# A change to a kernel

A Trainium2 kernel in raw Bass. Each change is traced through the code before it is run; then its result is given, and at the end why.

## The inputs

From the reference program:

~~~python
kernel_name = 'mk_xattn_ffn_d1_seqx_r8_1ece05'
~~~

The reference program's inputs, by name, type and shape:

~~~text
x: float32 [16, 256, 128]
ctx_768: float32 [16, 64, 96]
L0_xattn_Wq: float32 [128, 128]
L0_xattn_bq: float32 [128]
L0_xattn_Wk: float32 [96, 128]
L0_xattn_bk: float32 [128]
L0_xattn_Wv: float32 [96, 128]
L0_xattn_bv: float32 [128]
L0_xattn_Wo: float32 [128, 128]
L0_xattn_bo: float32 [128]
L0_ffn_gate_w: float32 [64, 128]
L0_ffn_gate_bias: float32 [64]
L0_ffn_eg_w: float32 [64, 64, 128]
L0_ffn_eu_w: float32 [64, 64, 128]
L0_ffn_ed_w: float32 [64, 128, 64]
L0_ffn_sg_w: float32 [128, 128]
L0_ffn_su_w: float32 [128, 128]
L0_ffn_sd_w: float32 [128, 128]
~~~

## The kernel

This version passes the check below. Parts that the changes do not touch are left out, as marked.

~~~python
from contextlib import ExitStack
import numpy as np
import concourse.bass as bass
from concourse import mybir
F32 = mybir.dt.float32
BF16 = mybir.dt.bfloat16
I32 = mybir.dt.int32
U32 = mybir.dt.uint32
ALU = mybir.AluOpType
ACT = mybir.ActivationFunctionType
AX = mybir.AxisListType
P = 128
B = 16
TPB = 2
TOK = TPB * P
KV = 64
D = 128
DC = 96
NH = 16
DH = D // NH
HP = NH // 2
VW = 32
PARTS = 3
BIAS_STEPS = 1 + PARTS ** 2
RG = 4
HR = NH // RG
CHUNK = 2 * TOK
E = 64
INTER = 64
G = 8
TOPK = 6
QUAD = 4
SLOTS = 4
YS_SLOTS = 4
U = P // 2
MOST_OPENED = TOK // U
HALVES = P // U
PAGES = (2 * E + B * TOK * TOPK // U) // HALVES
SPLIT = B - 4
SPLIT_UNITS = E + SPLIT * TOK * TOPK // U
NQ = PAGES // QUAD
OLD_PAGES = SPLIT_UNITS // HALVES
NEW_PAGES = PAGES - OLD_PAGES
HELD = E // (HALVES * QUAD)
SPLIT_QUAD = SPLIT_UNITS // HALVES // QUAD
UNIT_TILES = (SPLIT_UNITS - E + P - 1) // P
CODES = HALVES * P // (HALVES * QUAD)
FILL = B * TOK * TOPK // P // B
OLD_FILLS = 1 + OLD_PAGES // FILL
FILLS = OLD_FILLS + 1 + NEW_PAGES // FILL
FIRST_SUM = (E // HALVES + FILL) // QUAD + 4
STORE_BEHIND = SLOTS + 2
FIRST_STORE = FIRST_SUM + 2 * TPB + STORE_BEHIND
GATHERS_A_QUAD = TOPK // 2
FIRST_BEAT = FIRST_SUM - 6
LANDED_AT = FIRST_SUM - 3
MOST_A_QUAD = 4
SHARED_FIRST = 2
CODES_AT = 2
SHARED_AT = FIRST_SUM - 3
SCALE = 1.0 / float(np.sqrt(DH))
EPS = 1e-5
BIG = 3.0e38
TAKEN = -1.0e38
ROUTE_STEPS = 18
PLACE_STEPS = 19
VBUFS = 3
X_PIECES = ((0, 1), (1, 2), (2, 4), (4, 8), (8, 12), (12, 16))
CTX_PIECES = ((0, 1), (1, 2), (2, 6), (6, 16))
UPFRONT = 5
MADE = 9
XN2_SLOTS = 6
A_BATCH = TPB * TOPK
SENT_A_TURN = 10
HELD_BACK = 5
def build(nc, x, ctx_cols, wq, bq, wk, bk, wv, bv, wo, bo, gate_cols, gate_bias, expert_gu, expert_d, shared_gu, shared_d, out, old_pages, new_pages, old_results, new_results):
    with ExitStack() as ctx:
        def sb(name, shape, dt=F32):
            return ctx.enter_context(nc.sbuf_tensor(name, shape, dt))
        def ps(name, cols):
            return ctx.enter_context(nc.psum_tensor(name, [P, cols], F32))
        def sem(name):
            return ctx.enter_context(nc.semaphore(name))
        bank_s = ps("bank_s", RG * CHUNK)
        bank_q = ps("bank_q", 512)
        bank_o = ps("bank_o", 512)
        bank_r = ps("bank_r", 512)
        bank_w = ps("bank_w", 512)
# ... lines 89 to 97 left out
        xb = sb("xb", [P, B * TPB, D])
        ident = sb("ident", [P, P])
        before = sb("before", [P, P])
# ... lines 101 to 111 left out
        wo_s = sb("wo_s", [D, D])
# ... lines 113 to 120 left out
        bias_h = sb("bias_h", [P, TPB * D], BF16)
        row_h = sb("row_h", [P, P], BF16)
# ... lines 123 to 134 left out
        st2 = sb("st2", [P, TPB, 6])
# ... lines 136 to 146 left out
        o_t = sb("o_t", [P, TOK])
# ... lines 148 to 210 left out
        st1_done, mv1_done, st2_done, mv2_done = sem("st1_done"), sem("mv1_done"), sem("st2_done"), sem("mv2_done")
# ... lines 212 to 220 left out
        wo_done, x2_done = sem("wo_done"), sem("x2_done")
# ... lines 222 to 240 left out
        def line(ap):
            return ap.rearrange("(a n) -> a n", a=1)
        def col(ap):
            return ap.rearrange("(p a) -> p a", a=1)
        def pages_before(b):
            return (E if b < SPLIT else 2 * E) // HALVES + FILL * (b + 1)
        def quads_before(b):
            return pages_before(b) // QUAD
        def fills_before(b):
            if b < SPLIT:
                return 1 + (pages_before(b) - OLD_PAGES % FILL + FILL - 1) // FILL
            return OLD_FILLS + 1 + (pages_before(b) - OLD_PAGES - NEW_PAGES % FILL + FILL - 1) // FILL
        def quad_in(both, q):
            new = q >= SPLIT_QUAD
            at = q - SPLIT_QUAD if new else q
            return both[new][at:at + 1, :, :, :]
        def held(q):
            for start in (0, SPLIT_QUAD):
                if start <= q < start + HELD:
                    return HALVES * QUAD * (q - start)
            return None
        def read_before(q):
            return sum(held(i) is None for i in range(q))
        def code_of(q, half):
            n = q - HELD if q < SPLIT_QUAD else UNIT_TILES * (CODES // HALVES) + q - SPLIT_QUAD - HELD
            return codes[0:1, HALVES * n + half:HALVES * n + half + 1]
        def shared_of(q):
            b, odd = divmod(q - SHARED_AT, 2)
            b += SHARED_FIRST
            return (b, odd) if SHARED_FIRST <= b < B else (None, None)
        def on(n):
            return 0 <= n < B
        def norms(b):
            return slice(0 if on(b + 3) else TPB, 2 * TPB if on(b - 2) else TPB)
        def any_norm(b):
            return on(b + 3) or on(b - 2)
        FIRST_BODY, BODIES_END = -3, B + 3
        def filling(b):
            return 1 <= b <= 2
        block = ctx.enter_context(nc.Block())
        @block.sync
        def _(sp):
            def load_x(i):
                part = slice(TPB * X_PIECES[i][0], TPB * X_PIECES[i][1])
                sp.dma_start(xb[:, part, :], x_v[:, part, :]).then_inc(x_in[i], 16)
            def load_ctx(i):
                part = slice(CTX_PIECES[i][0], CTX_PIECES[i][1])
                sp.dma_start(ctx_t[:, part, :], ctx_cols[:, part, :]).then_inc(ctx_in[i], 16)
            def load_experts(w):
                part = slice(4 * w, 4 * w + 4)
                sp.dma_start(w_gu[:, part, :], expert_gu[:, part, :]).then_inc(experts_in, 16)
                sp.dma_start(w_d[0:INTER, part, :], expert_d[:, part, :]).then_inc(experts_in, 16)
                last = w == B - 1
                sp.dma_start(w_d[INTER:2 * INTER, 4 * w:4 * w + 4 - last, :], expert_d[:, 4 * w + 1:4 * w + 5 - last, :]).then_inc(experts_in, 16)
                if last:
                    sp.dma_start(w_d[INTER:2 * INTER, E - 1:E, :], expert_d[:, 0:1, :]).then_inc(experts_in, 16)
            def prefill(k):
                new = k >= OLD_FILLS
                pages, i = (new_pages, k - OLD_FILLS) if new else (old_pages, k)
                first = (NEW_PAGES if new else OLD_PAGES) % FILL
                start = 0 if i == 0 else (first + (i - 1) * FILL) * P
                rows = first if i == 0 else FILL
                if k > 0:
                    sp.wait_ge(prefilled, 16 * k)
                sp.dma_start(pages[start:start + rows * P, :].rearrange("(p r) h -> p (r h)", p=P),
                             empty[:, 0:rows, :].rearrange("p r h -> p (r h)")).then_inc(prefilled, 16)
            load_x(0)
            load_ctx(0)
# ... lines 309 to 330 left out
            def pages_complete(batches):
                for i in range(XN2_SLOTS):
                    sp.wait_ge(scattered[i], 16 * A_BATCH * ((batches - i + XN2_SLOTS - 1) // XN2_SLOTS))
            def store_results(q):
                j = q % SLOTS
                sp.wait_ge(y_ready, q + 1)
                sp.dma_start(quad_in(results_v, q).rearrange("a p g h -> (a p) g h"), y_s[j][:, :, :]).then_inc(y_out[j], 16)
            def store(b):
                sp.wait_ge(summed, TPB * (b + 1))
                sp.dma_start(out_v[:, b * TPB:(b + 1) * TPB, :], xb[:, b * TPB:(b + 1) * TPB, :]).then_inc(out_done, 16)
            stored = 0
            for q in range(NQ):
# ... lines 343 to 361 left out
        def _(pool):
            pool.memset(ident[:, :], 0.0).then_inc(zeroed, 1)
            pool.memset(head_mask[:, :], 1.0).then_inc(zeroed, 1)
            pool.wait_ge(zeroed, 2)
# ... lines 366 to 380 left out
            pool.iota(iota_e[:, :], [[1, E]], base=0, channel_multiplier=0,
                      allow_small_or_imprecise_dtypes=True).then_inc(made, 1)
            pool.iota(base2[:, :], [[U, E]], base=U, channel_multiplier=0,
                      allow_small_or_imprecise_dtypes=True).then_inc(made, 1)
            pool.iota(unit[:, :], [[P, UNIT_TILES]], base=E, channel_multiplier=1,
                      allow_small_or_imprecise_dtypes=True).then_inc(made, 1)
            for i in range(VBUFS):
                pool.memset(v_s[i][:, :, :], 0.0).then_inc(values_zeroed, 1)
            def inverse_deviations(b):
                part = norms(b)
                pool.wait_ge(ve_done, b + 4)
                if b >= FIRST_BODY + 2:
                    if on(b + 3):
                        pool.wait_ge(xn_ready, TPB * (b + 2))
                    if b >= 4:
                        pool.wait_ge(xn2_ready, TPB * (b - 3))
                pool.tensor_tensor(rstd[b % 2][:, part], ve[:, part], minus_half[:, part], ALU.pow).then_inc(rstd_done, 1)
            def scatter(n, t, k):
                if t == 0 and k == 0:
                    pool.wait_ge(place_ready, n + 1)
                    pool.wait_ge(xn2_ready, TPB * (n + 1))
                    pool.wait_ge(prefilled, 16 * fills_before(n))
                pool.indirect_dma_start(out=(new_pages if n >= SPLIT else old_pages)[:, :], out_offset=bass.IndirectOffsetOnAxis(
                    ap=place_i[:, TPB * n + t, k:k + 1], axis=0), in_=xn2[n % XN2_SLOTS][:, t, :],
                    in_offset=None).then_inc(scattered[n % XN2_SLOTS], 16)
            def sent_by(b):
                return max(0, SENT_A_TURN * (b - 2) - HELD_BACK)
            def scatters(first, after):
                for i in range(first, after):
                    n, place = divmod(i, A_BATCH)
                    scatter(n, place // TOPK, place % TOPK)
            def beat(q, part):
                if q >= NQ:
                    return
                if part == 0:
                    pool.wait_ge(act_ready, q + 1)
                elif part == 1:
                    pool.wait_ge(pxt_ready, min(q + 2, NQ))
                elif part == 2:
                    pool.wait_ge(h_ready, HALVES * (q + 1))
                else:
                    pool.wait_ge(y_ready, q)
# ... lines 423 to 450 left out
            def gather_beat(step):
                late, late_part = divmod(step, MOST_A_QUAD)
                q, part = divmod(step, GATHERS_A_QUAD)
                if LANDED_AT + late > FIRST_BEAT + q:
                    beat(LANDED_AT + late, late_part)
                else:
                    beat(FIRST_BEAT + q, (0, 2, 3)[part])
            def gather(n):
                landed = quads_before(n // TPB)
                done = (new_results[0:(landed - SPLIT_QUAD) * QUAD * P, :] if n // TPB >= SPLIT
                        else old_results[0:landed * QUAD * P, :])
                if n % TPB == 0:
                    for j in range(SLOTS):
# ... lines 464 to 466 left out
                for k in range(TOPK):
                    gather_beat(TOPK * n + k)
                    pool.indirect_dma_start(out=ys[n % YS_SLOTS][:, k, :], out_offset=None, in_=done,
                                            in_offset=bass.IndirectOffsetOnAxis(ap=place_i[:, n, k:k + 1], axis=0)
                                            ).then_inc(ys_in[n % YS_SLOTS], 16)
            for n in range(TPB * B):
                gather(n)
        @block.scalar
        def _(act):
            for dst, src in ((wq_s, wq), (wk_s, wk)):
                act.dma_start(dst[:, :], src).then_inc(proj_in, 16)
            for dst, src in ((bq_s, bq), (bk_s, bk)):
                act.dma_start(dst[:, :], col(src)).then_inc(qk_bias_in, 16)
            act.dma_start(wo_s[:, :], wo).then_inc(out_in, 16)
            act.dma_start(bv_s[:, :], col(bv)).then_inc(out_in, 16)
            act.dma_start(bo_s[:, :], line(bo).to_broadcast([P, D])).then_inc(out_in, 16)
            act.dma_start(gb_s[:, :], line(gate_bias).to_broadcast([P, E])).then_inc(gate_in, 16)
            def copy(dst, src):
                return act.activation(dst, src, ACT.Copy)
            def transposed_x(n):
                act.wait_ge(xt_done, n + 1)
                copy(xn_t[:, :], bank_q[:, 0:TOK]).then_inc(xts_ready, 1)
            def evacuate_qk(n):
                act.wait_ge(qkv_done, n + 1)
                act.activation(q_t[n % 2][:, :], bank_q[:, 0:TOK], ACT.Identity, bias=bqs_s[:, 0:1], scale=SCALE).then_inc(q_ready, 1)
                for i in range(HR):
                    act.activation(k_exp[n % 2][:, i * KV:(i + 1) * KV], bank_q[:, TOK:TOK + KV], ACT.Identity,
                                   bias=bkm_s[:, i:i + 1], scale=mask_r[:, i:i + 1]).then_inc(kexp_ready, 1)
            def transposed_x2(n):
                act.wait_ge(x2t_done, n + 1)
                copy(x_all[:, n * TOK:(n + 1) * TOK], bank_r[:, 0:TOK]).then_inc(x2t_ready, 1)
            def exps(b):
                if b > 0:
                    act.wait_ge(pv_done, b)
                for c in range(RG):
                    act.wait_ge(chunk_done, RG * b + c + 1)
                    act.activation(p_t[:, c, :], chunk[c], ACT.Exp).then_inc(p_ready, 1)
            def copy_raw(b):
                act.wait_ge(pv_done, b + 1)
                copy(o_raw[:, :, :].rearrange("p s q -> p (s q)"), bank_o[:, :]).then_inc(raw_ready, 1)
            def transposed_o(b):
                act.wait_ge(ot_done, b + 1)
                copy(o_t[:, :], bank_o[:, 0:TOK]).then_inc(ot_ready, 1)
            def half_tanh(n):
                act.wait_ge(logit_done, n + 1)
                act.activation(sig[:, :, :].rearrange("p t e -> p (t e)"), bank_r[:, TOK:TOK + TPB * E], ACT.Tanh,
                               scale=0.5).then_inc(sig_ready, 1)
            def evacuate_v(n):
                if n >= VBUFS:
                    act.wait_ge(pv_done, n - VBUFS + 1)
                for h in range(2):
                    rows = slice(h * KV, (h + 1) * KV)
                    copy(v_s[n % VBUFS][rows, :, h * (DH + 1):h * (DH + 1) + DH],
                         bank_q[rows, TOK + KV:TOK + KV + D].rearrange("p (a h d) -> p a h d", h=2, d=DH)[
                             :, :, h, :]).then_inc(vblk_ready, 1)
            def normalise(n, tile, dst, side, at, done):
                act.wait_ge(nmr_done, at + 4)
                for t in range(TPB):
                    c = tile + t
                    act.activation(dst[:, t, :], xb[:, TPB * n + t, :], ACT.Identity, bias=nmr[side][:, c:c + 1],
                                   scale=rstd[side][:, c:c + 1]).then_inc(done, 1)
            def normalise_x(n, side):
                normalise(n, 0, xn, side, n - 3, xn_ready)
            def normalise_x2(n, side):
                if n >= XN2_SLOTS:
                    act.wait_ge(scattered[n % XN2_SLOTS], 16 * A_BATCH * (n // XN2_SLOTS))
                normalise(n, TPB, xn2[n % XN2_SLOTS], side, n + 2, xn2_ready)
            def copy_ranks(n):
                act.wait_ge(ranks_done, n + 1)
                act.wait_ge(placed, PLACE_STEPS * n)
                copy(ranks[:, :, :].rearrange("p a e -> p (a e)"), bank_r[:, 0:(TPB + 1) * E]).then_inc(ranks_ready, 1)
            def body(b):
                side = b % 2
                if filling(b):
                    if on(b - 3):
                        copy_ranks(b - 3)
                    if on(b - 2):
                        normalise_x2(b - 2, side)
                    transposed_x(b + 2)
                    if on(b - 2):
                        transposed_x2(b - 2)
                    copy_raw(b - 1)
                    if on(b - 2):
                        half_tanh(b - 2)
                    transposed_o(b - 1)
                    exps(b)
                    evacuate_qk(b + 2)
                else:
                    if on(b + 2):
                        transposed_x(b + 2)
                    if on(b - 1):
                        copy_raw(b - 1)
                    if on(b - 3):
                        copy_ranks(b - 3)
                    if on(b - 2):
                        normalise_x2(b - 2, side)
                    if on(b - 2):
                        transposed_x2(b - 2)
                    if on(b):
                        exps(b)
                    if on(b - 2):
                        half_tanh(b - 2)
                    if on(b + 2):
                        evacuate_qk(b + 2)
                    if on(b - 1):
                        transposed_o(b - 1)
                if on(b + 2):
                    evacuate_v(b + 2)
                if on(b + 3):
                    normalise_x(b + 3, side)
            body(FIRST_BODY)
            act.wait_ge(dve_made, 2)
            act.wait_ge(values_zeroed, VBUFS)
            body(FIRST_BODY + 1)
            for b in range(FIRST_BODY + 2, BODIES_END):
                body(b)
            def page_x(q):
                act.wait_ge(pxt_done, q + 1)
                copy(pxt[q % 2][:, :], xt_ps[q % 2]).then_inc(pxt_ready, 1)
            def page_result(q):
                j = q % SLOTS
                act.wait_ge(y_done, q + 1)
                if q >= SLOTS:
                    act.wait_ge(y_out[j], 16 * (q // SLOTS))
                copy(y_s[j][:, :, :], y_ps[q % 2][:, :].rearrange("p (g h) -> p g h", g=QUAD)).then_inc(y_ready, 1)
            upper_experts = {}
            def fetch_gu_upper(q):
                act.wait_ge(codes_ready, 1)
                v = nc.values_load(code_of(q, 1), engines=(mybir.EngineType.Activation,), min_val=0,
                                   max_val=E ** QUAD - 1,
                                   skip_runtime_bounds_check_because="it packs four results of max_index over E experts")
                upper_experts[q] = [(v // E ** g) % E for g in range(QUAD)]
                if q >= 2:
                    act.wait_ge(gu_done, q - 1)
                for g, e in enumerate(upper_experts[q]):
                    copied = copy(gu_now[q % 2][:, g, 1, :], w_gu[:, bass.ds(e, 1), :].rearrange("p e i -> p (e i)"))
                copied.then_inc(gu_upper, 1)
            def fetch_d_upper(q):
                if q >= 3:
                    act.wait_ge(y_done, q - 2)
                for g, e in enumerate(upper_experts.pop(q)):
                    copied = copy(d_now[q % 3][INTER:2 * INTER, g, :],
                                  w_d[INTER:2 * INTER, bass.ds((e + (E - 1)) % E, 1), :].rearrange("p e h -> p (e h)"))
                copied.then_inc(d_upper, 1)
            def quad(q):
# ... lines 612 to 625 left out
            def shared(b):
                act.wait_ge(sh_in, b + 1)
                if b >= 2:
                    act.wait_ge(sh_ready, b - 1)
                act.activation(sh_act[b % 2][:, :], sh_bank[b % 2][:, 0:TOK], ACT.Silu).then_inc(sh_silu, 1)
# ... lines 631 to 638 left out
        def _(dve):
# ... lines 640 to 647 left out
            for g in range(QUAD):
                if g == 0:
                    dve.tensor_copy(digits[:, :, :], digit_at[:, :, 0, :]).then_inc(digits_made, 1)
                else:
                    dve.wait_ge(digits_made, g)
                    dve.scalar_tensor_tensor(out=digits[:, :, :], in0=digit_at[:, :, g, :], scalar=float(E ** g), in1=digits[:, :, :],
                                             op0=ALU.mult, op1=ALU.add).then_inc(digits_made, 1)
            for j in range(2):
                dve.memset(h_t[j][:, :, :, :], 0.0).then_inc(h_zeroed, 1)
# ... lines 657 to 661 left out
            for u in range(2):
                dve.tensor_reduce(mask_r[:, 2 * u:2 * u + 2], head_mask[:, :].rearrange("p (r u v) -> p u v r", r=RG, u=2)[:, 1 - u, :, :],
                                  AX.X, ALU.add).then_inc(masks_made, 1)
            dve.wait_ge(masks_made, 2)
            for u in range(2):
# ... lines 667 to 671 left out
            def x_tile(i):
                return xb[:, bass.ds(i, 1), :].rearrange("p t h -> p (t h)")
            def stats(n, t, st, st_done):
                dve.bn_stats(st[:, t, :], x_tile(TPB * n + t)).then_inc(st_done, 1)
            def aggregate(st, mv, mv_done):
                for t in range(TPB):
                    dve.bn_aggr(mv[:, t, :], st[:, t, :]).then_inc(mv_done, 1)
            def maxima(b, j):
                dve.tensor_reduce(minus_max[:, j, :].rearrange("p (r u s) -> p r u s", r=RG, u=2)[:, :, :, 0:2],
                                  bank_s[:, :].rearrange("p (r t u v k) -> p r t u v k", r=RG, t=TPB, u=2, k=KV)[:, :, j, :, :, :], AX.X,
                                  ALU.max, negate=True).then_inc(mx_done, 1)
            def routing(n, fillers):
                at = {}
                def chained(name, ins):
                    at[name] = len(at) + 1
                    ins.then_inc(route, 1)
                def after(name):
                    dve.wait_ge(route, n * ROUTE_STEPS + at[name])
                def filler():
                    if fillers:
                        fillers.pop(0)()
# ... lines 693 to 735 left out
            def place_step(n, name, ins):
                places_at.setdefault(name, len(places_at) + 1)
                ins.then_inc(placed, 1)
            def after_place_step(n, name):
                dve.wait_ge(placed, PLACE_STEPS * n + places_at[name])
            nothing = lambda: None
            def find_rows(n, midway):
# ... lines 743 to 748 left out
                if n == SPLIT:
                    dve.memset(fill[:, :], 0.0).then_inc(fresh, 1)
                    dve.tensor_scalar(base2[:, :], iota_e[:, :], 1.0, float(U), ALU.add, ALU.mult).then_inc(fresh, 1)
                    dve.wait_ge(fresh, 2)
                chained("filled_to", dve.tensor_tensor(filled_to[:, :], ranks[:, TPB, :], fill[:, :], ALU.add))
# ... lines 754 to 758 left out
                chained("row_here", dve.scalar_tensor_tensor(out=row[:, :, :], in0=rank[:, :, :], scalar=-float(U),
                                                             in1=both(base2), op0=ALU.add, op1=ALU.add))
                after("full")
                more = full
                for m in range(2, MOST_OPENED + 1):
                    chained(("opens", m), dve.scalar_tensor_tensor(out=opens[:, :], in0=filled_to[:, :], scalar=float(m * U),
                                                                   in1=more[:, :], op0=ALU.is_gt, op1=ALU.add))
                    more = opens
                    after(("opens", m))
                last_page = first_page[:, :] if n in (0, SPLIT) else next_page[:, n - 1, E - 1:E]
                chained("pages", dve.tensor_tensor_scan(next_page[:, n, :], opens[:, :], zeros[:, :], last_page, ALU.add, ALU.add))
                chained("fill", dve.scalar_tensor_tensor(out=fill[:, :], in0=opens[:, :], scalar=-float(U),
                                                         in1=filled_to[:, :], op0=ALU.mult, op1=ALU.add))
                midway()
                after("pages")
# ... lines 774 to 781 left out
                chained("on", dve.scalar_tensor_tensor(out=base2[:, :], in0=opens[:, :], scalar=float(U), in1=base2[:, :],
                                                       op0=ALU.mult, op1=ALU.add))
                after("jump")
                chained("jumped", dve.scalar_tensor_tensor(out=jumped[:, :, :], in0=rank[:, :, :], scalar=float(U),
                                                           in1=both(jump), op0=ALU.is_ge, op1=ALU.mult))
                chained("move", dve.tensor_tensor(move[:, :], jump[:, :], full[:, :], ALU.mult))
                after("jumped")
                chained("row", dve.tensor_tensor(row[:, :, :], row[:, :, :], jumped[:, :, :], ALU.add))
                after("move")
                chained("base2", dve.tensor_tensor(base2[:, :], base2[:, :], move[:, :], ALU.add))
            def pick_rows(n):
                after_place_step(n, "row")
                if n > 0:
                    dve.wait_ge(place_ready, n)
                place_step(n, "pick", dve.tensor_tensor(picked[:, :, :, :], is_expert[:, :, :, :],
                                                        row[:, :, :].unsqueeze(2).to_broadcast([P, TPB, TOPK, E]), ALU.mult))
                assert len(places_at) == PLACE_STEPS
            def places_to_int(n):
                after_place_step(n, "pick")
                with nc.allow_low_precision(reason="one row of at most 2 ** 15 and zeros are exact in float32"):
                    dve.tensor_reduce(place_i[:, TPB * n:TPB * (n + 1), :], picked[:, :, :, :], AX.X, ALU.add).then_inc(place_ready, 1)
            pv = bank_o[:, :].rearrange("p (a e) -> p a e", e=VW)[:, :, 0:2 * (DH + 1)].rearrange("p a (v e) -> p a v e", e=DH + 1)
            def sum_inverse(b):
                dve.wait_ge(back_done, b + 1)
                dve.reciprocal(rsum[:, :].rearrange("p (a v) -> p a v", v=2), pv[:, :, :, DH]).then_inc(rsum_done, 1)
            def divide_by_sum(b):
                dve.wait_ge(rsum_done, b + 1)
                dve.tensor_tensor(o_s[:, :, :].rearrange("p (a v) d -> p a v d", v=2), pv[:, :, :, 0:DH],
                                  rsum[:, :].rearrange("p (a v) -> p a v", v=2).unsqueeze(3).to_broadcast([P, TPB * HP, 2, DH]),
                                  ALU.mult).then_inc(o_ready, 1)
            def add_attention(b):
                dve.wait_ge(wo_done, b + 1)
                xt = xb[:, bass.ds(TPB * b, TPB), :]
                dve.tensor_tensor(xt, bank_o[:, TOK:2 * TOK].rearrange("p (t h) -> p t h", h=D), xt, ALU.add).then_inc(x2_done, 1)
            def residual_stats(n):
                for t in range(TPB):
                    stats(n, t, st2, st2_done)
            def first_stats(n, t):
                for i, (start, after) in enumerate(X_PIECES):
                    if n == start and t == 0:
                        dve.wait_ge(x_in[i], 16)
                if t == 0 and n > 0:
                    dve.wait_ge(mv1_done, TPB * n)
                stats(n, t, st1, st1_done)
            def deviations(b):
                part = norms(b)
                if on(b + 3):
                    dve.wait_ge(mv1_done, TPB * (b + 4))
                if on(b - 2):
                    dve.wait_ge(mv2_done, TPB * (b - 1))
                if b > FIRST_BODY:
                    dve.wait_ge(rstd_done, b + 3)
                dve.tensor_scalar(ve[:, part], mv[:, part, 1], EPS, None, ALU.add).then_inc(ve_done, 1)
            def shifts(b):
                part = norms(b)
                dve.wait_ge(rstd_done, b + 4)
                dve.scalar_tensor_tensor(out=nmr[b % 2][:, part], in0=mv[:, part, 0], scalar=-1.0, in1=rstd[b % 2][:, part],
                                         op0=ALU.mult, op1=ALU.mult).then_inc(nmr_done, 1)
            def both_maxima(b):
                dve.wait_ge(scores_done, b + 1)
                for j in range(TPB):
                    maxima(b, j)
            def less_max(b):
                dve.wait_ge(mxt_done, b + 1)
                for u in range(2):
                    dve.scalar_tensor_tensor(out=q_less[u][:, :], in0=bank_s[:, RG * CHUNK - TOK:], scalar=half_mask[:, u:u + 1],
                                             in1=q_t[b % 2][:, :], op0=ALU.mult, op1=ALU.add).then_inc(less_ready, 1)
            def places_first(b):
                shifts(b)
                if on(b - 3):
                    find_rows(b - 3, nothing)
                    pick_rows(b - 3)
                    places_to_int(b - 3)
                both_maxima(b)
                sum_inverse(b - 1)
                divide_by_sum(b - 1)
                less_max(b)
            def maxima_first(b):
                if on(b):
                    both_maxima(b)
                if any_norm(b):
                    shifts(b)
                less = (lambda: less_max(b)) if on(b) else nothing
                if on(b - 3):
                    find_rows(b - 3, less)
                else:
                    less()
                if on(b - 1):
                    sum_inverse(b - 1)
                if on(b - 3):
                    pick_rows(b - 3)
                if on(b - 1):
                    divide_by_sum(b - 1)
                if on(b - 3):
                    places_to_int(b - 3)
            def body(b):
                if filling(b):
                    places_first(b)
                    fillers = [nothing]
                else:
                    maxima_first(b)
                    fillers = [nothing]
                if on(b + 4):
                    fillers += [nothing, lambda: first_stats(b + 4, 0), nothing, lambda: first_stats(b + 4, 1)]
                if on(b - 2):
                    routing(b - 2, fillers)
                for step in fillers:
                    step()
                if on(b - 1):
                    add_attention(b - 1)
                    dve.wait_ge(x2_done, b)
                    residual_stats(b - 1)
                if any_norm(b):
                    dve.wait_ge(nmr_done, b + 4)
                if on(b - 1):
                    dve.wait_ge(st2_done, TPB * b)
                    aggregate(st2, mv2, mv2_done)
                if on(b + 4):
                    dve.wait_ge(st1_done, TPB * (b + 5))
                    aggregate(st1, mv1, mv1_done)
                if any_norm(b + 1):
                    deviations(b + 1)
            first_stats(0, 0)
            first_stats(0, 1)
            dve.wait_ge(st1_done, TPB)
            aggregate(st1, mv1, mv1_done)
            deviations(FIRST_BODY)
            dve.tensor_copy(before_h[:, :], before[:, :])
            dve.wait_ge(values_zeroed, VBUFS)
            for i in range(VBUFS):
                dve.memset(v_s[i][0:KV, :, DH:DH + 1], 1.0)
                dve.memset(v_s[i][KV:P, :, 2 * DH + 1:2 * DH + 2], 1.0)
# ... lines 914 to 916 left out
            dve.scalar_tensor_tensor(out=bkm_s[:, :], in0=mask_r[:, :], scalar=bk_s[:, 0:1], in1=below[:, :],
                                     op0=ALU.mult, op1=ALU.add).then_inc(dve_made, 1)
            body(FIRST_BODY + 1)
            dve.wait_ge(out_in, 48)
            dve.tensor_scalar(bv_rep[:, :], wo_s[:, :], 0.0, bv_s[:, 0:1], ALU.mult, ALU.add).then_inc(bvrep_ready, 1)
            body(FIRST_BODY + 2)
            dve.wait_ge(bias_done, 1)
            dve.tensor_tensor(bias_s[:, :].rearrange("p (t h) -> p t h", h=D), bank_o[:, 0:TPB * D].rearrange("p (t h) -> p t h", h=D),
                              bo_s[:, :].unsqueeze(1).to_broadcast([P, TPB, D]), ALU.add).then_inc(bias_part, 1)
            dve.wait_ge(bias_part, 1)
            steps = 1
            left = bias_s
            for r in range(PARTS):
                for g in range(r, PARTS):
                    rows = slice(g * VW, (g + 1) * VW)
                    dve.tensor_copy(bias_h[rows, :], left[rows, :]).then_inc(bias_part, 1)
                    steps += 1
                dve.wait_ge(bias_part, steps)
                for g in range(r + 1, PARTS):
                    rows = slice(g * VW, (g + 1) * VW)
                    dve.tensor_tensor(bias_rest[rows, :], left[rows, :], bias_h[rows, :], ALU.subtract).then_inc(bias_part, 1)
                    steps += 1
                dve.wait_ge(bias_part, steps)
                left = bias_rest
            dve.wait_ge(gate_in, 32)
            dve.tensor_scalar(gb_half[:, :], gb_s[:, :], 0.5, None, ALU.add)
            for b in range(FIRST_BODY + 3, BODIES_END):
                body(b)
            def count_units():
                for c in range(UNIT_TILES + 1):
                    batches, tile = (slice(0, SPLIT), c) if c < UNIT_TILES else (slice(SPLIT, B), 0)
                    size = batches.stop - batches.start
                    if c > 0:
# ... lines 950 to 958 left out
                dve.scalar_tensor_tensor(out=unit_expert[:, :], in0=batches_by[:, :], scalar=-float(E), in1=opened_by[:, :],
                                         op0=ALU.mult, op1=ALU.add).then_inc(counted, 1)
            def keep_codes():
                dve.wait_ge(codes_done, 1)
                dve.tensor_copy(codes[:, :], bank_w[0:1, 0:(UNIT_TILES + 1) * CODES]).then_inc(codes_ready, 1)
            lower_experts = {}
            def fetch_gu_lower(q):
                dve.wait_ge(codes_ready, 1)
                v = nc.values_load(code_of(q, 0), engines=(mybir.EngineType.DVE,), min_val=0,
                                   max_val=E ** QUAD - 1,
                                   skip_runtime_bounds_check_because="it packs four results of max_index over E experts")
                lower_experts[q] = [(v // E ** g) % E for g in range(QUAD)]
                if q >= 2:
                    dve.wait_ge(gu_done, q - 1)
                for g, e in enumerate(lower_experts[q]):
                    copied = dve.tensor_copy(gu_now[q % 2][:, g, 0, :], w_gu[:, bass.ds(e, 1), :].rearrange("p e i -> p (e i)"))
                copied.then_inc(gu_lower, 1)
            def fetch_d_lower(q):
                if q >= 3:
                    dve.wait_ge(y_done, q - 2)
                for g, e in enumerate(lower_experts.pop(q)):
                    copied = dve.tensor_copy(d_now[q % 3][0:INTER, g, :],
                                             w_d[0:INTER, bass.ds(e, 1), :].rearrange("p e h -> p (e h)"))
                copied.then_inc(d_lower, 1)
            def combine(n):
                dve.wait_ge(ys_in[n % YS_SLOTS], 16 * TOPK * (n // YS_SLOTS + 1))
                dve.wait_ge(sh_added, n // TPB + 1)
                xt = xb[:, n, :]
                for k in range(TOPK):
                    if k > 0:
                        dve.wait_ge(added, (TOPK - 1) * n + k)
                    part = dve.scalar_tensor_tensor(out=xt, in0=ys[n % YS_SLOTS][:, k, :], scalar=weight[:, n, k:k + 1], in1=xt,
                                                    op0=ALU.mult, op1=ALU.add)
                    part.then_inc(added if k < TOPK - 1 else summed, 1)
            def combine_next(q):
                n, odd = divmod(q - FIRST_SUM, 2)
                if n >= 0 and not odd:
                    combine(n)
# ... lines 997 to 1017 left out
            def shared_product(b):
                dve.wait_ge(sh_silu, b + 1)
                if b >= 2:
                    dve.wait_ge(sh_done, b - 1)
                dve.tensor_tensor(sh_h[b % 2][:, :], sh_bank[b % 2][:, TOK:2 * TOK], sh_act[b % 2][:, :],
                                  ALU.mult).then_inc(sh_ready, 1)
            def shared_sum(b):
                dve.wait_ge(sh_done, b + 1)
                xt = xb[:, bass.ds(TPB * b, TPB), :]
                dve.tensor_tensor(xt, sh_bank[b % 2][:, 0:TOK].rearrange("p (t h) -> p t h", h=D), xt, ALU.add).then_inc(sh_added, 1)
            dve.wait_ge(route, ROUTE_STEPS * B)
            dve.wait_ge(placed, PLACE_STEPS * B)
# ... lines 1030 to 1037 left out
        def _(pe):
            def transposes(outs, ins, done):
                for o, i in zip(outs, ins):
                    k = i.shape[0]
                    last = pe.transpose(o, i, ident[0:k, 0:k])
                last.then_inc(done, 1)
            def mm(dst, w, v):
                return pe.matmul(dst, w, v, start=True, stop=True)
            def transpose_x(n):
                pe.wait_ge(xn_ready, TPB * (n + 1))
                if n > 0:
                    pe.wait_ge(q_ready, n)
                    pe.wait_ge(kexp_ready, HR * n)
                    pe.wait_ge(vblk_ready, 2 * n)
                transposes([bank_q[:, t * P:(t + 1) * P] for t in range(TPB)], [xn[:, t, :] for t in range(TPB)], xt_done)
            def project(n):
                pe.wait_ge(xts_ready, n + 1)
                if n == 0:
                    pe.wait_ge(proj_in, 48)
                for i, (start, after) in enumerate(CTX_PIECES):
                    if n == start:
                        pe.wait_ge(ctx_in[i], 16)
                mm(bank_q[:, 0:TOK], wq_s[:, :], xn_t[:, :])
                mm(bank_q[:, TOK:TOK + KV], wk_s[:, :], ctx_t[:, n, 0:KV])
                mm(bank_q[:, TOK + KV:TOK + KV + D], ctx_t[:, n, :], wv_s[:, :]).then_inc(qkv_done, 1)
            def transpose_x2(n):
                pe.wait_ge(xn2_ready, TPB * (n + 1))
                pe.wait_ge(ranks_ready, n)
                transposes([bank_r[:, t * P:(t + 1) * P] for t in range(TPB)], [xn2[n % XN2_SLOTS][:, t, :] for t in range(TPB)], x2t_done)
            def logits(n):
                pe.wait_ge(x2t_ready, n + 1)
                if n == 0:
                    pe.wait_ge(gate_in, 32)
                for t in range(TPB):
                    last = mm(bank_r[:, TOK + t * E:TOK + (t + 1) * E], x_all[:, n * TOK + t * P:n * TOK + (t + 1) * P], gw_t[:, :])
                last.then_inc(logit_done, 1)
            def count_choosers(n):
                pe.wait_ge(chosen_ready, n + 1)
                mm(bank_r[:, 0:E], before_h[:, :], chosen[:, 0, :])
                pe.matmul(bank_r[:, E:2 * E], before_h[:, :], chosen[:, 1, :], start=True, stop=False)
                pe.matmul(bank_r[:, E:2 * E], ones_h[:, :], chosen[:, 0, :], start=False, stop=True)
                pe.matmul(bank_r[:, 2 * E:3 * E], ones_h[:, :], chosen[:, 0, :], start=True, stop=False)
                pe.matmul(bank_r[:, 2 * E:3 * E], ones_h[:, :], chosen[:, 1, :], start=False, stop=True).then_inc(ranks_done, 1)
            def scores(b):
                pe.wait_ge(q_ready, b + 1)
                pe.wait_ge(kexp_ready, HR * (b + 1))
                if b > 0:
                    pe.wait_ge(p_ready, RG * b)
                for j in range(TPB):
                    for r in range(RG):
                        rows = slice(r * VW, (r + 1) * VW)
                        last = mm(chunk[r][:, j * TOK:(j + 1) * TOK], q_t[b % 2][rows, j * P:(j + 1) * P], k_exp[b % 2][rows, :])
                last.then_inc(scores_done, 1)
            def transpose_max(b):
                pe.wait_ge(mx_done, TPB * (b + 1))
                transposes([bank_s[:, RG * CHUNK - TOK + t * P:RG * CHUNK - TOK + (t + 1) * P] for t in range(TPB)],
                           [minus_max[:, t, :] for t in range(TPB)], mxt_done)
            def products(b, c, u):
                rows = slice(c * VW, (c + 1) * VW)
                return mm(chunk[c][:, u * TOK:(u + 1) * TOK], k_exp[b % 2][rows, u * P:(u + 1) * P], q_less[u][rows, :])
            def shifted_scores(b):
                pe.wait_ge(less_ready, 2 * b + 1)
                for c in range(RG - 1):
                    products(b, c, 0)
                pe.wait_ge(less_ready, 2 * b + 2)
                products(b, RG - 1, 0)
                for c in range(RG):
                    products(b, c, 1).then_inc(chunk_done, 1)
            def values(b):
                pe.wait_ge(p_ready, RG * (b + 1))
                pe.wait_ge(vblk_ready, 2 * (b + 1))
                if b == 0:
                    pe.wait_ge(bias_part, BIAS_STEPS)
                else:
                    pe.wait_ge(x2_done, b)
                for a in range(HP):
                    j, half = a % RG, a // RG
                    last = mm(bank_o[j * VW:(j + 1) * VW, half * TOK:(half + 1) * TOK], v_s[b % VBUFS][:, a, :],
                              p_t[:, a // 2, (1 - a % 2) * TOK:(2 - a % 2) * TOK])
                last.then_inc(pv_done, 1)
            def transpose_back(b):
                pe.wait_ge(raw_ready, b + 1)
                transposes([bank_o[:, i * P:(i + 1) * P] for i in range(2 * TPB)],
                           [o_raw[:, i % 2, (i // 2) * P:(i // 2 + 1) * P] for i in range(2 * TPB)], back_done)
            def transpose_o(b):
                pe.wait_ge(o_ready, b + 1)
                o_flat = o_s[:, :, :].rearrange("p h d -> p (h d)")
                transposes([bank_o[:, t * P:(t + 1) * P] for t in range(TPB)],
                           [o_flat[:, t * P:(t + 1) * P] for t in range(TPB)], ot_done)
            def out_projection(b):
                pe.wait_ge(ot_ready, b + 1)
                rows = slice(0, PARTS * VW)
                pe.matmul(bank_o[:, TOK:TOK + TPB * D], row_h[rows, :], bias_h[rows, :], start=True, stop=False)
                for t in range(TPB):
                    last = pe.matmul(bank_o[:, TOK + t * D:TOK + (t + 1) * D], o_t[:, t * P:(t + 1) * P], wo_s[:, :],
                                     start=False, stop=t == TPB - 1)
                last.then_inc(wo_done, 1)
            def filling_body(b):
                values(b - 1)
                if on(b - 3):
                    count_choosers(b - 3)
                transpose_x(b + 2)
                if on(b - 2):
                    transpose_x2(b - 2)
                    logits(b - 2)
                transpose_back(b - 1)
                transpose_max(b)
                transpose_o(b - 1)
                shifted_scores(b)
                out_projection(b - 1)
                project(b + 2)
                scores(b + 1)
            def body(b):
                if filling(b):
                    filling_body(b)
                    return
                if on(b - 1):
                    values(b - 1)
                if on(b + 2):
                    transpose_x(b + 2)
                if on(b - 3):
                    count_choosers(b - 3)
                if on(b - 1):
                    transpose_back(b - 1)
                if on(b):
                    transpose_max(b)
                if on(b - 2):
                    transpose_x2(b - 2)
                if on(b):
                    shifted_scores(b)
                if on(b - 2):
                    logits(b - 2)
                if on(b + 2):
                    project(b + 2)
                if on(b + 1):
                    scores(b + 1)
                if on(b - 1):
                    transpose_o(b - 1)
                    out_projection(b - 1)
            pe.wait_ge(ident_made, 1)
            body(FIRST_BODY)
            body(FIRST_BODY + 1)
            pe.wait_ge(bvrep_ready, 1)
            for t in range(TPB):
                last = mm(bank_o[:, t * D:(t + 1) * D], bv_rep[:, :], wo_s[:, :])
            last.then_inc(bias_done, 1)
            pe.wait_ge(dve_made, 2)
            for b in range(FIRST_BODY + 2, BODIES_END):
                body(b)
            def page_x(q):
                j = q % SLOTS
                pe.wait_ge(page_in[j], 16 * (q // SLOTS + 1))
                transposes([xt_ps[q % 2][:, g * P:(g + 1) * P] for g in range(QUAD)], [pg[j][:, g, :] for g in range(QUAD)],
                           pxt_done)
            def gate_up(q):
                pe.wait_ge(pxt_ready, q + 1)
                first = held(q)
                if first is None:
                    pe.wait_ge(gu_lower, read_before(q) + 1)
                    pe.wait_ge(gu_upper, read_before(q) + 1)
                for u in range(HALVES * QUAD):
                    g, h = divmod(u, HALVES)
                    gu = gu_now[q % 2][:, g, h, :] if first is None else w_gu[:, first + u, :]
                    last = mm(gu_ps[q % 2][:, u * U:(u + 1) * U], gu, pxt[q % 2][:, u * U:(u + 1) * U])
                last.then_inc(gu_done, 1)
            def down(q):
                pe.wait_ge(h_ready, HALVES * (q + 1))
                first = held(q)
                if first is None:
                    pe.wait_ge(d_lower, read_before(q) + 1)
                    pe.wait_ge(d_upper, read_before(q) + 1)
                if q >= 2:
                    pe.wait_ge(y_ready, q - 1)
                for g in range(QUAD):
                    d = d_now[q % 3][:, g, :] if first is None else w_d[:, first + HALVES * g, :]
                    last = mm(y_ps[q % 2][:, g * D:(g + 1) * D], h_t[q % 2][:, g, :, :].rearrange("p h t -> p (h t)"), d)
                last.then_inc(y_done, 1)
            def shared_gate_up(b):
                cols = slice(b * TOK, (b + 1) * TOK)
                if b >= 2:
                    pe.wait_ge(sh_added, b - 1)
                    pe.wait_ge(codes_ready, 1)
                mm(sh_bank[b % 2][:, 0:TOK], sg_t[:, :], x_all[:, cols])
                mm(sh_bank[b % 2][:, TOK:2 * TOK], su_t[:, :], x_all[:, cols]).then_inc(sh_in, 1)
            def shared_down(b):
                pe.wait_ge(sh_ready, b + 1)
                for t in range(TPB):
                    end = mm(sh_bank[b % 2][:, t * D:(t + 1) * D], sh_h[b % 2][:, t * P:(t + 1) * P], sd_t[:, :])
                end.then_inc(sh_done, 1)
            def pack_codes():
                pe.wait_ge(counted, 2 * (UNIT_TILES + 1) + 1)
                pe.wait_ge(sh_added, SHARED_FIRST)
                pe.wait_ge(digits_made, QUAD)
                for c in range(UNIT_TILES + 1):
                    last = mm(bank_w[0:1, c * CODES:(c + 1) * CODES], unit_expert[:, c:c + 1], digits[:, :, :].rearrange("p q h -> p (q h)"))
                last.then_inc(codes_done, 1)
            pe.wait_ge(p_ready, RG * B)
            pe.wait_ge(x2_done, B)
            pe.wait_ge(ranks_ready, B)
            pe.wait_ge(shared_in, 32)
            pe.wait_ge(vblk_ready, 2 * B)
            for b in range(SHARED_FIRST):
                shared_gate_up(b)
            page_x(0)
            pe.wait_ge(h_zeroed, 2)
            pe.wait_ge(experts_in, 48 * B + 16)
            for q in range(NQ):
                gate_up(q)
                if q + 1 < NQ:
                    page_x(q + 1)
                b, odd = shared_of(q)
                if b is not None and not odd:
                    shared_gate_up(b)
                if b is not None and odd:
                    shared_down(b)
                if q > 0:
                    down(q - 1)
                if q == CODES_AT:
                    pack_codes()
                if q == 0:
# ... lines 1258 to 1260 left out
INPUTS = ["x", "ctx_768", "L0_xattn_Wq", "L0_xattn_bq", "L0_xattn_Wk", "L0_xattn_bk", "L0_xattn_Wv", "L0_xattn_bv",
          "L0_xattn_Wo", "L0_xattn_bo", "L0_ffn_gate_w", "L0_ffn_gate_bias", "L0_ffn_eg_w", "L0_ffn_eu_w",
          "L0_ffn_ed_w", "L0_ffn_sg_w", "L0_ffn_su_w", "L0_ffn_sd_w"]
def kernel(**inputs):
    import concourse.bacc as bacc
    from concourse.bass_utils import run_bass_kernel_spmd
    nc = bacc.Bacc("TRN2", target_bir_lowering=False, num_devices=1)
    w = {name.replace("L0_xattn_", "").replace("L0_ffn_", ""): np.asarray(inputs[name]) for name in INPUTS}
    ctx_cols = w["ctx_768"].transpose(2, 0, 1)
# ... lines 1270 to 1277 left out
    for name, a in layouts.items():
        a = np.ascontiguousarray(a)
        arrays[f"in_{name}"] = a
        args.append(nc.dram_tensor(f"in_{name}", a.shape, mybir.dt.from_np(a.dtype), kind="ExternalInput").ap())
    args.append(nc.dram_tensor("out_x", (B, TOK, D), F32, kind="ExternalOutput").ap())
    args += [nc.dram_tensor(f"{age}_{what}", (n * P, D), F32, kind="Internal").ap()
# ... lines 1284 to 1287 left out
~~~

## The check

Each version is built for the chip and then run in the instruction-level simulator with its race detector on. The run must end, and the outputs must be finite and agree with the reference within bounds. A version can fail by a data race, a semaphore race, a deadlock, NaN or inf, wrong values, a read of memory that it has not written, or a refusal by the build. The simulator fills memory that was never written with NaN and refuses most reads of bytes that still belong to an earlier tile.

## Change 1, to the kernel above

~~~diff
--- before.py
+++ after.py
@@ -507,6 +507,9 @@
             def transposed_o(b):
                 act.wait_ge(ot_done, b + 1)
                 copy(o_t[:, :], bank_o[:, 0:TOK]).then_inc(ot_ready, 1)
+            def keep_x2(b):
+                act.wait_ge(st2_done, TPB * (b + 1))
+                copy(xb[:, TPB * b:TPB * (b + 1), :], bank_w[:, 0:TPB * D].rearrange("p (t h) -> p t h", h=D)).then_inc(x2_done, 1)
             def half_tanh(n):
                 act.wait_ge(logit_done, n + 1)
                 act.activation(sig[:, :, :].rearrange("p t e -> p (t e)"), bank_r[:, TOK:TOK + TPB * E], ACT.Tanh,
@@ -530,6 +533,7 @@
             def normalise_x2(n, side):
                 if n >= XN2_SLOTS:
                     act.wait_ge(scattered[n % XN2_SLOTS], 16 * A_BATCH * (n // XN2_SLOTS))
+                act.wait_ge(x2_done, n + 1)
                 normalise(n, TPB, xn2[n % XN2_SLOTS], side, n + 2, xn2_ready)
             def copy_ranks(n):
                 act.wait_ge(ranks_done, n + 1)
@@ -572,6 +576,8 @@
                         transposed_o(b - 1)
                 if on(b + 2):
                     evacuate_v(b + 2)
+                if on(b - 1):
+                    keep_x2(b - 1)
                 if on(b + 3):
                     normalise_x(b + 3, side)
             body(FIRST_BODY)
@@ -809,13 +815,10 @@
                 dve.tensor_tensor(o_s[:, :, :].rearrange("p (a v) d -> p a v d", v=2), pv[:, :, :, 0:DH],
                                   rsum[:, :].rearrange("p (a v) -> p a v", v=2).unsqueeze(3).to_broadcast([P, TPB * HP, 2, DH]),
                                   ALU.mult).then_inc(o_ready, 1)
-            def add_attention(b):
-                dve.wait_ge(wo_done, b + 1)
-                xt = xb[:, bass.ds(TPB * b, TPB), :]
-                dve.tensor_tensor(xt, bank_o[:, TOK:2 * TOK].rearrange("p (t h) -> p t h", h=D), xt, ALU.add).then_inc(x2_done, 1)
             def residual_stats(n):
+                dve.wait_ge(wo_done, n + 1)
                 for t in range(TPB):
-                    stats(n, t, st2, st2_done)
+                    dve.bn_stats(st2[:, t, :], bank_w[:, t * D:(t + 1) * D]).then_inc(st2_done, 1)
             def first_stats(n, t):
                 for i, (start, after) in enumerate(X_PIECES):
                     if n == start and t == 0:
@@ -888,8 +891,6 @@
                 for step in fillers:
                     step()
                 if on(b - 1):
-                    add_attention(b - 1)
-                    dve.wait_ge(x2_done, b)
                     residual_stats(b - 1)
                 if any_norm(b):
                     dve.wait_ge(nmr_done, b + 4)
@@ -1108,8 +1109,6 @@
                 pe.wait_ge(vblk_ready, 2 * (b + 1))
                 if b == 0:
                     pe.wait_ge(bias_part, BIAS_STEPS)
-                else:
-                    pe.wait_ge(x2_done, b)
                 for a in range(HP):
                     j, half = a % RG, a // RG
                     last = mm(bank_o[j * VW:(j + 1) * VW, half * TOK:(half + 1) * TOK], v_s[b % VBUFS][:, a, :],
@@ -1124,12 +1123,18 @@
                 o_flat = o_s[:, :, :].rearrange("p h d -> p (h d)")
                 transposes([bank_o[:, t * P:(t + 1) * P] for t in range(TPB)],
                            [o_flat[:, t * P:(t + 1) * P] for t in range(TPB)], ot_done)
+            def residual(b):
+                rows = slice(0, PARTS * VW)
+                if b > 0:
+                    pe.wait_ge(x2_done, b)
+                    pe.wait_ge(st2_done, TPB * b)
+                pe.matmul(bank_w[:, 0:TPB * D], row_h[rows, :], bias_h[rows, :], start=True, stop=False)
+                for t in range(TPB):
+                    pe.matmul(bank_w[:, t * D:(t + 1) * D], ident[:, :], xb[:, TPB * b + t, :], start=False, stop=False)
             def out_projection(b):
                 pe.wait_ge(ot_ready, b + 1)
-                rows = slice(0, PARTS * VW)
-                pe.matmul(bank_o[:, TOK:TOK + TPB * D], row_h[rows, :], bias_h[rows, :], start=True, stop=False)
                 for t in range(TPB):
-                    last = pe.matmul(bank_o[:, TOK + t * D:TOK + (t + 1) * D], o_t[:, t * P:(t + 1) * P], wo_s[:, :],
+                    last = pe.matmul(bank_w[:, t * D:(t + 1) * D], o_t[:, t * P:(t + 1) * P], wo_s[:, :],
                                      start=False, stop=t == TPB - 1)
                 last.then_inc(wo_done, 1)
             def filling_body(b):
@@ -1142,6 +1147,7 @@
                     logits(b - 2)
                 transpose_back(b - 1)
                 transpose_max(b)
+                residual(b - 1)
                 transpose_o(b - 1)
                 shifted_scores(b)
                 out_projection(b - 1)
@@ -1172,6 +1178,7 @@
                 if on(b + 1):
                     scores(b + 1)
                 if on(b - 1):
+                    residual(b - 1)
                     transpose_o(b - 1)
                     out_projection(b - 1)
             pe.wait_ge(ident_made, 1)
@@ -1233,6 +1240,7 @@
                 last.then_inc(codes_done, 1)
             pe.wait_ge(p_ready, RG * B)
             pe.wait_ge(x2_done, B)
+            pe.wait_ge(st2_done, TPB * B)
             pe.wait_ge(ranks_ready, B)
             pe.wait_ge(shared_in, 32)
             pe.wait_ge(vblk_ready, 2 * B)
~~~

### Trace

1. Hunks in order.
- ACT: new `keep_x2(b)` waits `st2_done`, copies `bank_w[:, 0:256]` into `xb` tiles 2b, 2b+1, increments `x2_done`.
- ACT: `normalise_x2(n)` gains a wait `x2_done >= n + 1`.
- ACT body: `keep_x2(b - 1)` between `evacuate_v` and `normalise_x`.
- DVE: `add_attention` removed; `residual_stats` waits `wo_done`, reads `bank_w`, increments `st2_done`.
- DVE body: the call and its `x2_done` wait removed.
- PE `values`: the wait `x2_done >= b` removed (`bank_o`).
- PE: new `residual(b)` opens a group in `bank_w` from `row_h`, `bias_h`, `ident`, `xb`; `out_projection` moves from `bank_o` to `bank_w`.
- PE bodies: `residual(b - 1)` added twice.
- PE tail: wait `st2_done >= 32`.

2. Operands. `bank_w` is 512 fp32 columns; the group covers columns 0:256, inside one bank. The opening matmul has `start=True` over 128 partitions and all 256 columns; the later ones have `start=False` and add on 0:128 and 128:256. The Trainium skill, "PSUM — Partial Sum Buffer", states that a matmul without the first flag adds where an earlier matmul wrote, and that a first flag clears only the bank of its own output. The matmuls between `residual` and `out_projection` (`transpose_o`, `shifted_scores`) go to `bank_o` and `bank_s`, so the group's bits survive. `ident` and `xb` are both F32 in SBUF, shapes [128,128]. DVE and ACT each read PSUM with one tensor input. The sum is bias + x + o·Wo, as before.

3. Who reads and writes `bank_w`, trip by trip? Batch 0: `residual(0)` and `out_projection(0)` in PE body 1 raise `wo_done` to 1. DVE body 1 waits `wo_done >= 1`, two `bn_stats` give `st2_done` = 2. ACT body 1 waits `st2_done >= 2`, copies, `x2_done` = 1. `residual(1)` waits `x2_done >= 1` and `st2_done >= 2`. Batch 7: 8, 16, 8. Batch 15: 16, 32, 16. The three engines take the bank in turn, so no collision. The tail waits `x2_done >= 16` before `pack_codes` and the expert phase. The printed lines have no other writer of `bank_w` in the attention phase; aliases such as `sh_bank` are left out.

4. Is `bias_h` complete for `residual(0)`? `values(0)` opens the same PE body and waits `bias_part >= BIAS_STEPS` = 10; the DVE count is 1 + (3+2) + (2+1) + (1+0) = 10, which agrees. `ident` sits behind `pe.wait_ge(ident_made, 1)`.

5. New PE read of `xb` batch b: has the load landed? DVE `first_stats` waits `x_in[i]`, then `mv1_done`, `ve_done`, `rstd_done`, `nmr_done`, ACT `normalise_x(b)`, `xn_ready`, and `transpose_x(b)` waits `xn_ready >= 2(b + 1)` in PE body b−2, ahead of `residual(b)` in body b+1. Closed by that wait.

6. New ACT write of `xb` batch b against earlier readers. PE `residual(b)` precedes the matmul carrying `wo_done`; the Trainium skill, "TensorE: Matmul & The Clock Gate", states that matmuls finish in program order. ACT `normalise_x(b)` and DVE `first_stats(b)` are upstream of `xn_ready`, which PE waited on, and `wo_done` → `st2_done` carries that to `keep_x2`. Later readers: `normalise_x2(n)` waits `x2_done >= n + 1` on the same engine; `shared_sum` waits `sh_done`, raised by PE after the tail wait on `x2_done`; `combine` waits `sh_added`; SP's `store(b)` waits `summed >= TPB * (b + 1)`, raised by `combine`.

7. Waits that left with the removed code: `wo_done` (moved to `residual_stats`), DVE's `x2_done >= b` (DVE no longer reads `xb` there), PE's `x2_done >= b` in `values`. What else did the last one order? `values(b)` writes all of `bank_o`. Earlier readers of batch b−1: `copy_raw`, `divide_by_sum`, `transposed_o`. `transpose_back(b-1)` waits `raw_ready >= b`, `transpose_o(b-1)` waits `o_ready >= b`, `out_projection(b-1)` waits `ot_ready >= b`, all in PE body b, before `values(b)` in body b+1. `bank_o` is covered. `o_t` is rewritten by `transposed_o(b)` after `ot_done`, from a PE instruction later than `out_projection(b-1)`.

8. Did the removed waits order `st2`? `residual_stats(n)` overwrites `st2`, read by `aggregate(st2, ...)` of batch n−1 one DVE body earlier. `deviations(b + 1)` at the end of that body waits `mv2_done >= TPB * b`: after batch 0's aggregate in body 1, `deviations(2)` waits 2; in body 16 `any_norm(17)` holds and the wait is 32. Ordered.

9. Can the new waits close a cycle? `keep_x2(b-1)` in ACT body b needs DVE `residual_stats(b-1)`, late in DVE body b, which needs PE `out_projection(b-1)` at the end of PE body b, and everything before it in DVE body b.
- PE body b up to that point needs from ACT body b: `transposed_x`, `copy_raw`, `normalise_x2`, `transposed_x2`, `transposed_o(b-1)`; all precede `keep_x2`. `scores(b+1)` needs `p_ready >= 4(b+1)` from `exps(b)`, also earlier, and `q_ready >= b + 2` from body b−1.
- DVE body b needs `half_tanh(b-2)` and `copy_ranks(b-3)`, both earlier in ACT body b; the waits inside `routing` and `find_rows` are left out.
- The only ACT step after `keep_x2` is `normalise_x(b+3)`, raising `xn_ready` to 2(b+4). Its consumers: `transpose_x(b+3)` in PE body b+1, and `inverse_deviations(c)` waiting 2(c+2), so c = b+2. Neither feeds DVE body b, whose `shifts(b)` needs `inverse_deviations(b)`: `xn_ready >= 2(b+2)`, from ACT body b−2.
- Pool order: `inverse_deviations(b)` waits `ve_done >= b + 4` from the end of DVE body b−1 already; the loop interleaving it with scatters is left out.

10. Filling bodies by hand. Body 1: ACT runs `transposed_x(3)`, `copy_raw(0)`, `transposed_o(0)`, `exps(1)`, `evacuate_qk(3)`, `evacuate_v(3)`, `keep_x2(0)`. PE reaches `out_projection(0)` after `shifted_scores(1)`, needing `less_max(1)` from `places_first(1)`, which precedes `residual_stats(0)`. `project(3)` needs only `xts_ready >= 4`. Body 2: `normalise_x2(0)` waits `x2_done >= 1`, and `residual(1)` waits 1 and 2, all raised in body 1. `residual(b-1)` and `normalise_x2(b-2)` both ask for `x2_done >= b - 1`, from `keep_x2(b-2)` one body back. Last: `keep_x2(15)` in body 16, `normalise_x2(15)` in body 17, within `BODIES_END` = 19. No cycle.

11. Can different increments meet a wait? `x2_done` now rises only on ACT, `st2_done` only on DVE. `st2_done` cannot pass 2(b+1) before `keep_x2(b)` completes, since `residual(b+1)` waits `x2_done >= b + 1`. `x2_done` cannot reach n+2 before `normalise_x2(n)` passes its wait, as `keep_x2(n+1)` follows it in ACT body n+2.

12. Values. The residual x now passes through an fp32 matmul with the identity, and the statistics come from the same fp32 sum that ACT copies to `xb`. The Trainium skill does not say how exactly an fp32 matmul reproduces its operand; `out_projection` with F32 `o_t` and `wo_s` adds into the same fp32 accumulator, and apart from that identity matmul the order of additions is the only arithmetic change printed.

13. Weighing. No fault follows from the printed lines. The riskiest new access is `keep_x2` reading `bank_w` and overwriting `xb`: `act.wait_ge(st2_done, TPB * (b + 1))` puts it after the DVE reads and the PE group, and `pe.wait_ge(x2_done, b)` holds the next group back. The remaining risk lies in left-out lines, a race on an alias of `bank_w` first and a cycle through the Pool loop second. The forecast is a pass.

Verdict before the run: it passes the check (chance of passing: 80 in 100).

### Result

The version passed the check. It also gave the right result on a Trainium2 chip.

## Why change 1 passed

A near version failed with a data race:

~~~text
PsumBankConflict: PSUM bank conflict (core 0): Activation READ(bank_w) and the earlier DVE READ(bank_w) both use PSUM bank 7, partitions 0-31, and nothing orders them: the earlier instruction is DVE instruction #89 and engine Activation is only synchronized with DVE instructions through #85.
Prior Instruction I-8249 : DVE BNStats out=[dt.float32@st2_set+6:[[12, 128], [1, 6]]] in=[dt.float32@bank_w_set+128:[[512, 128], [1, 128]]]  update:S[st2_done]++1
Current Instruction I-2274 : ACT Activation wait:S[wo_done]>=1 out=[dt.float32@xb_set:[[4096, 128], [1, 256]]] in=[dt.float32@bank_w_set:[[512, 128], [1, 256]], 0, 1, 0] func=ActivationFunctionType.Copy  update:S[x2_done]++1
~~~

From that version to this one:

~~~diff
--- before.py
+++ after.py
@@ -509,5 +509,5 @@
                 copy(o_t[:, :], bank_o[:, 0:TOK]).then_inc(ot_ready, 1)
             def keep_x2(b):
-                act.wait_ge(wo_done, b + 1)
+                act.wait_ge(st2_done, TPB * (b + 1))
                 copy(xb[:, TPB * b:TPB * (b + 1), :], bank_w[:, 0:TPB * D].rearrange("p (t h) -> p t h", h=D)).then_inc(x2_done, 1)
             def half_tanh(n):
~~~

The place most open to failure is `bank_w`, which now has two readers on different engines: DVE `bn_stats` in `residual_stats` and the ACT copy in `keep_x2`. The deciding rule comes from the Trainium skill, "PSUM — Partial Sum Buffer": two engines in one bank and quadrant at once collide, read against read included, and the readers mostly get wrong data. The message states the same conflict.

In the near version `keep_x2` had `act.wait_ge(wo_done, b + 1)`, the event that also releases DVE. Both engines were ordered after the matmuls but not against each other. The message names the pair for batch 0: I-8249, the `bn_stats` reading `bank_w_set+128` into `st2_set+6` (t = 1), and I-2274, the copy waiting `S[wo_done]>=1`, both in bank 7.

This version has `act.wait_ge(st2_done, TPB * (b + 1))`. For b = 0 the value is 2, reached only after both `bn_stats` have finished. These follow `dve.wait_ge(wo_done, n + 1)`, so the copy is also behind the matmul group. `pe.wait_ge(x2_done, b)` in `residual` keeps the next group out until the copy ends. PE, DVE and ACT therefore use the bank in turn.

No chip result is shown for the near version; this version gave the right result on the chip.

The trace in hindsight. Step 3 decided it: the chain `wo_done` → `st2_done` → `x2_done` recounts as 1, 2, 1 for batch 0, 8, 16, 8 for batch 7 and 16, 32, 16 for batch 15, and step 13 named the closing wait. Step 7 left out `sum_inverse`, which also reads `bank_o` and is covered because `divide_by_sum` waits `rsum_done`, and step 9's list for PE left out `copy_ranks(b-3)`, which `transpose_x2(b-2)` needs through `ranks_ready` and which also precedes `keep_x2`.

Steps 3 and 9 rested on left-out lines (aliases such as `sh_bank`, the waits in `routing` and `find_rows`, the Pool loop); the pass shows no race or cycle there in this run. Step 12's doubt about x passing through an fp32 identity matmul is settled for these inputs by the simulator check and the chip result.

To carry over. When a change gives one PSUM bank and quadrant two readers on different engines, check that one reader is ordered after the other's completion, for example by a wait on its count or through a chain of other engines' waits; a shared wait on the matmul's semaphore does not keep two reads of a bank apart.
